# Sharing the magnitude scan of the next batch between VectorE and ScalarE, with per-slot semaphores and adjusted scaling limits

A Trainium2 kernel in raw Bass, reviewed for correctness before it was run.

## The reference

~~~python
import numpy as np
import jax
import jax.numpy as jnp
def _softmax(x, axis=-1):
    return jax.nn.softmax(x, axis=axis)
def _gelu(x):
    return jax.nn.gelu(x, approximate=True)
def _silu(x):
    return jax.nn.silu(x)
def _sigmoid(x):
    return jax.nn.sigmoid(x)
def _layernorm(x, axis=-1, eps=1e-5):
    m = jnp.mean(x, axis=axis, keepdims=True)
    v = jnp.var(x, axis=axis, keepdims=True)
    return (x - m) / jnp.sqrt(v + eps)
def _scatter_add(tgt, idx, src, axis=0):
    return tgt.at[idx].add(src)
def _segment_sum(src, seg, n):
    return jax.ops.segment_sum(src, seg, n)
kernel_name = 'mk_conv_seq_d1_conv_nchw512_70007c'
def setup_inputs(seed: int = 0):
    np.random.seed(seed)
    _w = jnp.asarray
    def _rec_inputs():
        import jax
        import jax.numpy as jnp
        _gk = jax.random.key(seed)
        x = -9.26e-05 + 0.9999 * jax.random.normal(jax.random.fold_in(_gk, 1), (8, 512, 96, 96), jnp.float32)
        return x
    x = _rec_inputs()
    def _L0_conv_setup():
        import jax, jax.numpy as jnp
        import numpy as np
        key = jax.random.key(seed)
        ks = jax.random.split(key, 4)
        B, C, H, W = (8, 512, 96, 96)
        Cq = C // 8
        s = 1.0 / np.sqrt(C)
        return {'x': jax.random.normal(ks[0], (B, C, H, W), jnp.float32), 'Wq': jax.random.normal(ks[1], (Cq, C), jnp.float32) * s, 'bq': jnp.zeros((Cq,), jnp.float32), 'Wk': jax.random.normal(ks[2], (Cq, C), jnp.float32) * s, 'bk': jnp.zeros((Cq,), jnp.float32), 'Wv': jax.random.normal(ks[3], (C, C), jnp.float32) * s, 'bv': jnp.zeros((C,), jnp.float32), 'gamma': jnp.full((1,), 0.1, jnp.float32)}
    _L0_conv_all = _L0_conv_setup()
    _L0_conv_in = {k: v for k, v in _L0_conv_all.items() if k in ('Wq', 'bq', 'Wk', 'bk', 'Wv', 'bv', 'gamma', )}
    del _L0_conv_all
    return {
        "x": x,
        "L0_conv_Wq": _L0_conv_in["Wq"],
        "L0_conv_bq": _L0_conv_in["bq"],
        "L0_conv_Wk": _L0_conv_in["Wk"],
        "L0_conv_bk": _L0_conv_in["bk"],
        "L0_conv_Wv": _L0_conv_in["Wv"],
        "L0_conv_bv": _L0_conv_in["bv"],
        "L0_conv_gamma": _L0_conv_in["gamma"],
    }
def reference(x, L0_conv_Wq, L0_conv_bq, L0_conv_Wk, L0_conv_bk, L0_conv_Wv, L0_conv_bv, L0_conv_gamma):
    import jax
    import jax.numpy as jnp
    def _L0_conv_ref(x, Wq, bq, Wk, bk, Wv, bv, gamma):
        import jax, jax.numpy as jnp
        import numpy as np
        B, C, H, W = x.shape
        q = jnp.einsum('bchw,oc->bohw', x, Wq) + bq[None, :, None, None]
        k = jnp.einsum('bchw,oc->bohw', x, Wk) + bk[None, :, None, None]
        v = jnp.einsum('bchw,oc->bohw', x, Wv) + bv[None, :, None, None]
        eH = jnp.einsum('bchw,bcpw->bhwp', q, k)
        diag = jnp.eye(H, dtype=bool)[None, :, None, :]
        eH = jnp.where(diag, -jnp.inf, eH)
        eW = jnp.einsum('bchw,bchp->bhwp', q, k)
        att = jax.nn.softmax(jnp.concatenate([eH, eW], axis=3), axis=3)
        attH, attW = (att[..., :H], att[..., H:])
        outH = jnp.einsum('bcpw,bhwp->bchw', v, attH)
        outW = jnp.einsum('bchp,bhwp->bchw', v, attW)
        return gamma.reshape(()) * (outH + outW) + x
    def _gn(v, G=32, eps=1e-5):
        B_, C_, H_, W_ = v.shape
        g = v.reshape(B_, G, C_ // G, H_, W_)
        m = jnp.mean(g, axis=(2, 3, 4), keepdims=True)
        s = jnp.var(g, axis=(2, 3, 4), keepdims=True)
        return ((g - m) / jnp.sqrt(s + eps)).reshape(v.shape)
    def _ln_c(v, eps=1e-6):
        m = jnp.mean(v, axis=1, keepdims=True)
        s = jnp.var(v, axis=1, keepdims=True)
        return (v - m) / jnp.sqrt(s + eps)
    def _ln_t(v, eps=1e-5):
        m = jnp.mean(v, axis=-1, keepdims=True)
        s = jnp.var(v, axis=-1, keepdims=True)
        return (v - m) / jnp.sqrt(s + eps)
    def _to_tokens(v):
        B_, C_, H_, W_ = v.shape
        return v.reshape(B_, C_, H_ * W_).transpose(0, 2, 1)
    def _from_tokens(t, like):
        B_, C_, H_, W_ = like.shape
        return t.transpose(0, 2, 1).reshape(B_, C_, H_, W_)
    x = _L0_conv_ref(x, L0_conv_Wq, L0_conv_bq, L0_conv_Wk, L0_conv_bk, L0_conv_Wv, L0_conv_bv, L0_conv_gamma)
    return x
_drawn_inputs = setup_inputs
def setup_inputs(seed=0):
    import zlib
    import numpy as np
    out = dict(_drawn_inputs(seed))
    spreads = {'L0_conv_bq': (0.0, 0.377), 'L0_conv_bk': (0.0, 0.8), 'L0_conv_bv': (0.0, 0.8)}
    factors = {}
    for name, (base, spread) in spreads.items():
        noise = np.random.default_rng([zlib.crc32(name.encode()), seed]).standard_normal(out[name].shape)
        drawn = base * np.exp(spread * noise) if base else spread * noise
        out[name] = jnp.asarray(drawn.astype(out[name].dtype))
    for name, factor in factors.items():
        out[name] = (out[name] * factor).astype(out[name].dtype)
    return out
~~~

## The kernel before

This version passed the check below.

Parts that the change does not touch are left out, as marked.

~~~python
from contextlib import ExitStack
import concourse.bass as bass
from concourse import mybir
F32 = mybir.dt.float32
F16 = mybir.dt.float16
BF16 = mybir.dt.bfloat16
I32 = mybir.dt.int32
ALU = mybir.AluOpType
ACT = mybir.ActivationFunctionType
AX_X = mybir.AxisListType.X
RMAX = bass.bass_isa.ReduceOp.max
P = 128
EXPONENT = 0x7F800000
TOP = 2.0 ** 14
TINY = 2.0 ** -40
MASKED = -1e38
ROW, COL = 0, 1
def criss_cross_attention(nc, x, wqkT, wvT, bqk, bv, gamma, out):
    B, C, H, W = x.shape
    L = H
    assert H == W and C % P == 0 and L <= P
    HW = H * W
    CT = C // P
    CQ = wqkT.shape[1] // 2
    assert 2 * CQ == P
    BLK = 256
    PT = BLK // P
    NB = HW // BLK
    assert BLK % P == 0 and NB % 2 == 0
    SUBS = PT + 1
    ITEMS = NB * SUBS
    G = 4
    NG = L // G
    NP = NG // 2
    PAIRS = 2 * NP
    TT = 2
    TP = CT // TT
    HALF = 2 * NG * TT
    GROUPS = TP * HALF
    VU = 6
    LOADS = GROUPS // TT
    assert LOADS % VU == 0 and CT % TT == 0
    CH = 2 * G * W
    NCH = HW // CH
    SCW = 1536
    SCAN = HW * CT // SCW
    NXT = 2
    AHEAD = 2
    OUTS = 3
    V_OUT = 3
    QK_PIECES = 8
    HEAD = 20
    STATS = 6
    TURN = 10
    S_ITEMS = HEAD + NP + STATS
    T_ITEMS = ITEMS - S_ITEMS
    DEAL = (T_ITEMS - TURN) // 2
    assert T_ITEMS == 2 * DEAL + TURN
    RES_LAG = 2
    STORE_LAG = 14
    PROLOGUE_LAG = 4
    PROLOGUE_SCAN = 4 + 3 * (SCAN - 1) + PROLOGUE_LAG
# ... lines 63 to 67 left out
    vT = nc.dram_tensor("v_pixel_major", [B, HW, CT * 2 * P], F16, kind="Internal").ap()
# ... lines 69 to 72 left out
    qk = nc.dram_tensor("qk_halves", [B, 2, P, HW], F16, kind="Internal").ap()
    qk_store = qk.rearrange("b a p n -> b p a n")
    base = [(nc.sbuf_base + 63) // 64 * 64]
    def place(name, shape, dt, at=None):
        size = 1
        for n in shape[1:]:
            size *= n
        size *= 2 if dt in (BF16, F16) else 4
        where = base[0] if at is None else at
        t = nc.alloc_sbuf_tensor_at(name, shape, dt, offset=where)
        if at is None:
            step = 64 if size >= 64 else 32
            base[0] += (size + step - 1) // step * step
        return t, where
    acc0, acc0_at = place("acc0", [P, HW], F32)
# ... lines 88 to 91 left out
    k_lo, _ = place("k_lo", [P, HW], F16, at=acc1_at)
    x_next = [place(f"x_next{s}", [P, SCW], F32, at=acc1_at + 2 * HW + s * SCW * 4)[0] for s in range(NXT)]
    at = acc1_at + 2 * HW + NXT * SCW * 4
    njoint, _ = place("njoint", [L, L], F32, at=at)
    shift, _ = place("shift", [L, 2, L], F32, at=at + L * 4)
    scaled, _ = place("scaled", [L, 2, L], F32, at=at + 3 * L * 4)
    factor_rowT, _ = place("factor_rowT", [L, L], F32, at=at + 5 * L * 4)
    assert 2 * HW + NXT * SCW * 4 + 6 * L * 4 <= 4 * HW
    prob_row, prob_row_at = place("prob_row", [L, L, L], F32)
    prob_col, prob_col_at = place("prob_col", [L, L, L], F32)
# ... lines 102 to 107 left out
    FIRST = 6
    x_first = [place(f"x_first{k}", [P, SCW], F32, at=prob_col_at + k * SCW * 4)[0] for k in range(FIRST)]
    assert FIRST * SCW * 4 <= L * L * 4 and SCAN % FIRST == 0 and SCAN % NXT == 0
    wqk_hi, _ = place("wqk_hi", [P, CT, P], F16)
    wqk_lo, _ = place("wqk_lo", [P, CT, P], F16)
# ... lines 113 to 134 left out
    wmax, _ = place("wmax", [P, 3], F32)
    xmax_blk, _ = place("xmax_blk", [P, SCAN], F32)
    xmax_own, _ = place("xmax_own", [P, 1], F32)
    xmax, _ = place("xmax", [P, 1], F32)
    bound, _ = place("bound", [P, 3], F32)
    floor2, _ = place("floor2", [P, 3], F32)
    unscale, _ = place("unscale", [P, 3], F32)
# ... lines 142 to 144 left out
    S_FACTOR, O_FACTOR, SCALE_QK, SCALE_V, SCALE_X, BIAS_QK, EVAC_QK, EVAC_V = range(8)
# ... lines 146 to 150 left out
    with ExitStack() as ctx:
        pair = [ctx.enter_context(nc.psum_tensor(f"banks{2 * k}{2 * k + 1}", [P, 2, 512], F32)) for k in range(4)]
        bank = [pair[k // 2][:, k % 2, :] for k in range(8)]
        def sem(name):
            return ctx.enter_context(nc.semaphore(name))
        weights_loaded = sem("weights_loaded")
        ident_zero = sem("ident_zero")
        consts_set = sem("consts_set")
        const_chain = sem("const_chain")
        wmax_own_ready = sem("wmax_own_ready")
        wmax_ready = sem("wmax_ready")
        w_scale_chain = sem("w_scale_chain")
        w_hi_ready = sem("w_hi_ready")
        weights_split = sem("weights_split")
        waits_carried = sem("waits_carried")
        x_first_loaded = [sem(f"x_first_loaded{k}") for k in range(FIRST)]
        x_first_seen = sem("x_first_seen")
        x_next_loaded = [sem(f"x_next_loaded{s}") for s in range(NXT)]
        x_next_seen = sem("x_next_seen")
        xmax_own_ready = sem("xmax_own_ready")
        xmax_ready = sem("xmax_ready")
        scale_chain = sem("scale_chain")
        att_saved = sem("att_saved")
        proj_ready = sem("proj_ready")
        att_ready = sem("att_ready")
        x_loaded = [sem(f"x_loaded{s}") for s in range(2)]
        x_hi_ready = sem("x_hi_ready")
        x_split = sem("x_split")
        v_mm = sem("v_mm")
        v_hi_ready = sem("v_hi_ready")
        v_ready = sem("v_ready")
        v_stored = [sem(f"v_stored{k}") for k in range(V_OUT)]
        qk_mm = sem("qk_mm")
        qk_evac = sem("qk_evac")
# ... lines 185 to 213 left out
        CHAIN = 7
        LINKS = 5
        ROUNDS = {"v": NB * PT // V_OUT, "x": NB // 2, "load": LOADS // VU}
# ... lines 217 to 219 left out
        T_BANK = 6
# ... lines 221 to 228 left out
        def wait_alone(eng, semaphore, value):
            eng.wait_ge(semaphore, value)
            eng.sem_inc(waits_carried, 1)
        def group_at(i):
            return i // HALF, (COL, ROW)[i // (NG * TT) % 2], i // TT % NG, i % TT
# ... lines 234 to 239 left out
        def pair_at(p):
            return (ROW, p) if p < NP else (COL, p - NP)
        def scan_at_pair(p):
            return range(p * SCAN // PAIRS, (p + 1) * SCAN // PAIRS)
        def groups_after(k, items):
            if not items:
# ... lines 246 to 252 left out
        def _(sp):
            for k in range(V_OUT):
                sp.sem_inc(v_stored[k], 16)
            for s in range(2):
                sp.sem_inc(qk_stored[s], 16)
            for tt in range(TT):
                for c in range(NCH):
                    sp.sem_inc(out_stored[tt][c], 16)
            sp.dma_start(wqk_raw[:, :, :], wqkT.rearrange("(t c) o -> c t o", c=P)).then_inc(weights_loaded, 16)
            sp.dma_start(wv_raw[:, :, :], wvT.rearrange("(t c) o -> c t o", c=P)).then_inc(weights_loaded, 16)
            sp.dma_start(bqk_col[:, :], bqk.rearrange("(c u) -> c u", u=1)).then_inc(weights_loaded, 16)
            with nc.allow_non_contiguous_dma(reason="a few columns of constants"):
                sp.dma_start(bv_col[:, :], bv.rearrange("(t c) -> c t", c=P)).then_inc(weights_loaded, 16)
                sp.dma_start(gamma_col[:, :], gamma.rearrange("(a u) -> a u", u=1).broadcast_to([P, 1])).then_inc(
                    weights_loaded, 16
                )
            def load_next(batch, scan, c):
                sp.wait_ge(x_next_seen, scan * SCAN + c + 1)
                for w in range(0, SCW, SCW // 2):
                    sp.dma_start(
                        x_next[c % NXT][:, w:w + SCW // 2], x_scan[batch, :, c * SCW + w:c * SCW + w + SCW // 2]
                    ).then_inc(x_next_loaded[c % NXT], 16)
            def load_qk(b):
                for s in range(2):
                    wait_alone(sp, qk_stored[s], (b + 1) * (ROUNDS["x"] * 16) + 16)
                for tt in range(TT):
                    for c in range(NCH):
                        wait_alone(sp, out_stored[tt][c], b * (TP * 16) + 16)
                for piece in range(QK_PIECES):
                    c = piece * 2 // QK_PIECES
                    px = slice(piece * HW // QK_PIECES, (piece + 1) * HW // QK_PIECES)
                    sp.dma_start(q_both[0:CQ, px], qk[b, 0, 0:CQ, px]).then_inc(qk_loaded[c], 16)
                    sp.dma_start(q_both[CQ:P, px], qk[b, 1, 0:CQ, px]).then_inc(qk_loaded[c], 16)
                    sp.dma_start(k_hi[0:CQ, px], qk[b, 0, CQ:P, px]).then_inc(qk_loaded[c], 16)
                    sp.dma_start(k_hi[CQ:P, px], qk[b, 0, CQ:P, px]).then_inc(qk_loaded[c], 16)
                    sp.dma_start(k_lo[0:CQ, px], qk[b, 1, CQ:P, px]).then_inc(qk_loaded[c], 16)
                    sp.dma_start(k_lo[CQ:P, px], qk[b, 1, CQ:P, px]).then_inc(qk_loaded[c], 16)
            def load_v(b, n):
                tp, o, h, _ = group_at(n * TT)
                u = n % VU
                if n >= VU:
                    sp.wait_ge(o_mm, b * GROUPS + (n - VU + 1) * TT + ONE0)
                sp.dma_start(
                    v_in[u][:, :, :, :, :].rearrange("p s y a c -> p s (y a c)"),
                    vT_load[o][b, tp, :, h * G:(h + 1) * G, :],
                ).then_inc(v_loaded[u], 16)
            def store_chunk(b, g):
                tp, o, h, tt = group_at(g)
                px = slice(h // 2 * CH, (h // 2 + 1) * CH)
                sp.wait_ge(res_added[tt][h // 2], b * (TP * 16) + tp * 16 + 16)
                sp.dma_start(out_acc[b, tp * TT + tt, :, px], acc[tt][:, px]).then_inc(out_stored[tt][h // 2], 16)
            def batch(b, items):
                load_qk(b)
                if items:
                    for c in range(NXT):
                        load_next((b + 2) % B, b + 1, c)
                for t in range(V_OUT):
                    wait_alone(sp, v_stored[t], (b + 1) * (ROUNDS["v"] * 16) + 16)
                wait_alone(sp, o_mm, b * GROUPS + ONE0)
                for n in range(VU):
                    load_v(b, n)
                for p in range(PAIRS):
                    if items:
                        for c in scan_at_pair(p):
                            if c + NXT < SCAN:
                                load_next((b + 2) % B, b + 1, c + NXT)
                for g in range(GROUPS):
                    tp, o, h, tt = group_at(g)
                    if tt and g // TT + VU < LOADS:
                        load_v(b, g // TT + VU)
                    if g % HALF >= STORE_LAG:
                        tp, o, h, tt = group_at(g - STORE_LAG)
                        if o == ROW and h % 2:
                            store_chunk(b, g - STORE_LAG)
                    if g % HALF == HALF - 1:
                        for last in range(g - STORE_LAG + 1, g + 1):
                            if group_at(last)[2] % 2:
                                store_chunk(b, last)
            with sp.Fori(0, SCAN // FIRST) as i:
                for k in range(FIRST):
                    sp.wait_ge(x_first_seen, i * FIRST + k + 1)
                    sp.dma_start(
                        x_first[k][:, :], x_scan[0, :, bass.ds((i * FIRST + k) * SCW, SCW)]
                    ).then_inc(x_first_loaded[k], 16)
            for c in range(SCAN):
                load_next(1, 0, c)
            with sp.Fori(0, B - 1) as b:
                batch(b, True)
            batch(B - 1, False)
            for tt in range(TT):
                for c in range(NCH):
                    sp.wait_ge(out_stored[tt][c], B * (TP * 16) + 16)
        @block.gpsimd
        def _(pool):
            pool.sem_inc(qk_ready, QK_READY0)
            nc.gpsimd.memset(ident[:, :], 0.0).then_inc(ident_zero, 1)
            nc.gpsimd.memset(diag_bf[:, :, :], 0.0).then_inc(ident_zero, 1)
# ... lines 350 to 363 left out
            pool.wait_ge(wmax_ready, 1)
            def reduce_xmax(scan):
                wait_alone(pool, xmax_own_ready, scan + 1)
                nc.gpsimd.partition_all_reduce(xmax[:, :], xmax_own[:, :], P, RMAX).then_inc(xmax_ready, 1)
                wait_alone(pool, xmax_ready, scan + 1)
            def low_qk(m, n):
                pool.wait_ge(qk_hi_ready, m * NB + n + 1)
# ... lines 371 to 373 left out
            def item(m, i):
                n, sub = divmod(i, SUBS)
                if sub == 0 and n > 0:
                    low_qk(m, n - 1)
                if sub == PT and n == NB - 1:
                    low_qk(m, n)
            def normalise(b, j):
# ... lines 381 to 396 left out
            def batch(b, items):
                LA = AHEAD + 2
# ... lines 399 to 412 left out
                for k in range(T_ITEMS if items else GROUPS):
# ... lines 414 to 417 left out
                    for g in groups_after(k, items):
                        tp, o, h, tt = group_at(g)
                        if tp == 0 and tt == 0 and g // TT + LA < 2 * NG:
                            normalise(b, g // TT + LA)
                        if g % HALF >= RES_LAG:
                            tp, o, h, tt = group_at(g - RES_LAG)
                            if o == ROW and h % 2:
                                add_residual(b, g - RES_LAG)
                        if g % HALF == HALF - 1:
                            for last in range(g - RES_LAG + 1, g + 1):
                                add_residual(b, last)
            reduce_xmax(0)
            for i in range(ITEMS):
                item(0, i)
                if i == PROLOGUE_SCAN + 2:
                    reduce_xmax(1)
            with pool.Fori(0, B - 1) as b:
                batch(b, True)
            batch(B - 1, False)
        @block.scalar
        def _(act):
            act.sem_inc(e_ready, E0)
            act.sem_inc(col_act, ONE0)
            act.wait_ge(w_scale_chain, 4)
            nc.scalar.activation(wqk_hi[:, :, :], wqk_raw[:, :, :], ACT.Copy, scale=w_scale[:, 0:1]).then_inc(
                w_hi_ready, 1
            )
            nc.scalar.activation(wv_hi[:, :, :], wv_raw[:, :, :], ACT.Copy, scale=w_scale[:, 1:2]).then_inc(
                w_hi_ready, 1
            )
            def load_block(m, n):
                act.wait_ge(x_split, m * NB + n - 2 + SPLIT0 + 1)
                act.dma_start(x_raw[n % 2][:, :, :], x_blk[m % B, :, :, n * BLK:(n + 1) * BLK]).then_inc(
                    x_loaded[n % 2], 16
                )
            def store_v(m, n, j):
                tile = n * PT + j
                k = tile % V_OUT
                act.wait_ge(v_ready, m * (NB * PT) + tile + 1 + V_READY0)
                act.dma_start(
                    vT[m, n * BLK + j * P:n * BLK + (j + 1) * P, :],
                    v_out[k][:, :, :, :].rearrange("p t a c -> p (t a c)"),
                ).then_inc(v_stored[k], 16)
            def store_qk(m, n):
                act.wait_ge(qk_ready, m * NB + n + 1 + QK_READY0)
                px = slice(n * BLK, (n + 1) * BLK)
                act.dma_start(qk_store[m, :, :, px], qk_pair[n % 2][:, :, :]).then_inc(qk_stored[n % 2], 16)
            def split_hi(m, n):
                if n == 0:
                    wait_alone(act, proj_ready, m + 1)
                act.wait_ge(x_loaded[n % 2], m * (ROUNDS["x"] * 16) + (n // 2 + 1) * 16)
                act.wait_ge(qk_mm, m * NB + n - 2 + QK_MM0 + 1)
                nc.scalar.activation(
                    x_hi[n % 2][:, :, :], x_raw[n % 2][:, :, :], ACT.Copy, scale=proj[:, SCALE_X:SCALE_X + 1]
                ).then_inc(x_hi_ready, 1)
            def high_v(m, n, j):
                tile = n * PT + j
                k = tile % V_OUT
                act.wait_ge(v_mm, m * (NB * PT) + tile + 1)
                act.wait_ge(v_stored[k], m * (ROUNDS["v"] * 16) + (tile // V_OUT) * 16 + 16)
                nc.scalar.activation(
                    v_out[k][:, :, 0, :], bank[tile % 2][:, :].rearrange("p (t c) -> p t c", t=CT), ACT.Copy,
                    scale=proj[:, EVAC_V:EVAC_V + 1],
                ).then_inc(v_hi_ready, 1)
            def high_qk(m, n):
                act.wait_ge(qk_evac, m * NB + n + 1 + ONE0)
                act.wait_ge(qk_stored[n % 2], m * (ROUNDS["x"] * 16) + (n // 2) * 16 + 16)
                nc.scalar.copy(qk_pair[n % 2][:, 0, :], qk_f32[:, :]).then_inc(qk_hi_ready, 1)
            def item(m, i):
                n, sub = divmod(i, SUBS)
                if sub == 0:
                    if n > 0:
                        high_qk(m, n - 1)
                    if n + 1 < NB:
                        split_hi(m, n + 1)
                if sub < PT:
                    high_v(m, n, sub)
                if sub > 0:
                    store_v(m, n, sub - 1)
                if sub == 1 and n > 0:
                    store_qk(m, n - 1)
                if i == 1:
# ... lines 500 to 508 left out
            def exp_pair(b, p):
                o, q = pair_at(p)
                n = b * PAIRS + p
                act.wait_ge(nmax_ready, n + 1)
                for g in range(G):
                    strip = slice((q * 2 + 1) * G + g, (q * 2 + 1) * G + g + 1)
# ... lines 515 to 518 left out
                    )
                act.wait_ge(s_shifted, n + 1)
                strips = slice(q * 2 * G, q * 2 * G + G)
                nc.scalar.activation(prob[o][:, strips, :], prob[o][:, strips, :], ACT.Exp).then_inc(e_ready, 1)
            def high_parts(b, j):
                o, h = strips_at(j)
                act.wait_ge(pT_ready, b * (2 * NG) + j + 1)
                nc.scalar.activation(
                    parts[o][:, h * G:(h + 1) * G, 0, :], strip_bank[T_BANK + j % 2][:, :, :], ACT.Copy, scale=TOP
                ).then_inc(p_hi_ready, 1)
            def evacuate_column(b, g):
                tp, o, h, tt = group_at(g)
                if h == 0 and tp == 0:
                    wait_alone(act, s_ready, (b + 1) * PAIRS)
                if h == 0 and tp > 0:
                    for c in range(NCH):
                        wait_alone(act, out_stored[tt][c], b * (TP * 16) + tp * 16 + 16)
                act.wait_ge(o_mm, b * GROUPS + g + 1 + ONE0)
                nc.scalar.activation(
                    acc_strips[tt][COL][:, h * G:(h + 1) * G, :], out_bank[g % OUTS], ACT.Identity,
                    scale=att[:, O_FACTOR:O_FACTOR + 1], bias=gbv_col[:, tp * TT + tt:tp * TT + tt + 1],
                ).then_inc(col_act, 1)
            def batch(b, items):
                wait_alone(act, att_ready, b + 1)
                for k in range(HEAD):
                    if items:
                        item(b + 1, k)
                for p in range(PAIRS):
                    if items and p < NP:
                        item(b + 1, HEAD + p)
                    exp_pair(b, p)
                for k in range(STATS):
                    if k == 2:
                        act.wait_ge(shift_ready, b + 1)
                        nc.scalar.activation(scaled[:, :, :], shift[:, :, :], ACT.Exp).then_inc(shift_exp, 1)
                    if items:
                        item(b + 1, HEAD + NP + k)
                for j in range(AHEAD):
                    high_parts(b, j)
                for k in range(T_ITEMS if items else GROUPS):
                    if items:
                        item(b + 1, S_ITEMS + k)
                    for g in groups_after(k, items):
                        tp, o, h, tt = group_at(g)
                        if tp == 0 and tt == 0 and g // TT + AHEAD < 2 * NG:
                            high_parts(b, g // TT + AHEAD)
                        if o == COL and tt == 0:
                            evacuate_column(b, g)
                if items:
                    split_hi(b + 2, 0)
            for n in range(2):
                load_block(0, n)
            split_hi(0, 0)
            for i in range(ITEMS):
                item(0, i)
            split_hi(1, 0)
            with act.Fori(0, B - 1) as b:
                batch(b, True)
            batch(B - 1, False)
        @block.vector
        def _(dve):
            dve.sem_inc(x_first_seen, FIRST)
            dve.sem_inc(x_next_seen, NXT)
            dve.sem_inc(v_ready, V_READY0)
            dve.sem_inc(qk_evac, ONE0)
            dve.sem_inc(x_split, SPLIT0)
            dve.sem_inc(row_added, ONE0)
            dve.sem_inc(col_dve, ONE0)
            dve.sem_inc(p_ready, P0)
            dve.wait_ge(weights_loaded, 5 * 16)
            nc.vector.tensor_scalar(gbv_col[:, :], bv_col[:, :], gamma_col[:, 0:1], None, ALU.mult).then_inc(
                const_chain, 1
            )
            for k, src in enumerate((wqk_raw[:, :, :], wv_raw[:, :, :])):
                nc.vector.tensor_reduce(
                    bound[:, k:k + 1], src, mybir.AxisListType.XY, ALU.max, apply_absolute_value=True
                ).then_inc(const_chain, 1)
            nc.vector.tensor_reduce(wmax_own[:, 2:3], bqk_col[:, :], AX_X, ALU.max, apply_absolute_value=True)
            dve.wait_ge(const_chain, 3)
            nc.vector.tensor_scalar(wmax_own[:, 0:2], bound[:, 0:2], float(C), None, ALU.mult).then_inc(
                wmax_own_ready, 1
            )
# ... lines 601 to 603 left out
            dve.wait_ge(wmax_ready, 1)
            w_step(1, nc.vector.tensor_scalar(w_floor2[:, :], wmax[:, 0:2], TINY, None, ALU.max))
            w_step(2, nc.vector.tensor_scalar(
                w_floor2[:, :].bitcast(I32), w_floor2[:, :].bitcast(I32), EXPONENT, None, ALU.bitwise_and
            ))
            w_step(3, nc.vector.tensor_scalar(w_unscale[:, :], w_floor2[:, :], 1.0 / TOP, None, ALU.mult))
            w_step(4, nc.vector.reciprocal(w_scale[:, :], w_unscale[:, :]))
            dve.wait_ge(w_hi_ready, 2)
            nc.vector.scalar_tensor_tensor(
                out=wqk_lo[:, :, :], in0=wqk_raw[:, :, :], scalar=w_scale[:, 0:1], in1=wqk_hi[:, :, :],
                op0=ALU.mult, op1=ALU.subtract,
            ).then_inc(weights_split, 1)
            nc.vector.scalar_tensor_tensor(
                out=wv_lo[:, :, :], in0=wv_raw[:, :, :], scalar=w_scale[:, 1:2], in1=wv_hi[:, :, :],
                op0=ALU.mult, op1=ALU.subtract,
            ).then_inc(weights_split, 1)
            def make_scales(scan, has_earlier=True):
                def step(k, ins):
                    ins.then_inc(scale_chain, 1)
                    dve.wait_ge(scale_chain, scan * CHAIN + k)
                dve.wait_ge(xmax_ready, scan + 1)
                nc.vector.tensor_scalar(bound[:, 1:2], xmax[:, :], wmax[:, 1:2], TINY, ALU.mult, ALU.max)
                nc.vector.tensor_scalar(bound[:, 2:3], xmax[:, :], TINY, None, ALU.max)
                step(1, nc.vector.tensor_scalar(bound[:, 0:1], xmax[:, :], wmax[:, 0:1], wmax[:, 2:3], ALU.mult, ALU.add))
                step(2, nc.vector.tensor_scalar(bound[:, 0:1], bound[:, 0:1], TINY, None, ALU.max))
                step(3, nc.vector.tensor_scalar(
                    floor2[:, :].bitcast(I32), bound[:, :].bitcast(I32), EXPONENT, None, ALU.bitwise_and
                ))
                step(4, nc.vector.tensor_scalar(unscale[:, :], floor2[:, :], 1.0 / TOP, None, ALU.mult))
                step(5, nc.vector.reciprocal(scales_next[:, SCALE_QK:SCALE_X + 1], unscale[:, :]))
                nc.vector.scalar_tensor_tensor(
                    out=scales_next[:, EVAC_QK:EVAC_V + 1], in0=scales_next[:, SCALE_QK:SCALE_V + 1],
                    scalar=unscale[:, 2:3], in1=w_unscale[:, :], op0=ALU.mult, op1=ALU.mult,
                )
                nc.vector.tensor_scalar(
                    scales_next[:, BIAS_QK:BIAS_QK + 1], bqk_col[:, :], scales_next[:, SCALE_QK:SCALE_QK + 1], None,
                    ALU.mult,
                )
                nc.vector.tensor_scalar(
                    scales_next[:, S_FACTOR:S_FACTOR + 1], unscale[:, 0:1], unscale[:, 0:1], None, ALU.mult
                )
                step(6, nc.vector.tensor_scalar(
                    scales_next[:, O_FACTOR:O_FACTOR + 1], unscale[:, 1:2], gamma_col[:, 0:1], 1.0 / TOP,
                    ALU.mult, ALU.mult,
# ... lines 648 to 678 left out
            def item(m, i):
                n, sub = divmod(i, SUBS)
                if sub == 1 and n + 1 < NB:
                    split_lo(m, n + 1)
                if sub < PT:
# ... lines 684 to 693 left out
            def score_pair(b, p):
# ... lines 695 to 698 left out
                nc.vector.tensor_reduce(
                    nmax[o][:, both].rearrange("p (u g) -> p u g", u=2), pair_strips[p % 2], AX_X, ALU.max,
                    negate=True,
                ).then_inc(nmax_raw, 1)
# ... lines 703 to 705 left out
                nc.vector.tensor_scalar(
                    nmax[o][:, both], nmax[o][:, both], att[0:L, S_FACTOR:S_FACTOR + 1], None, ALU.mult
                ).then_inc(nmax_ready, 1)
                dve.wait_ge(nmax_ready, n + 1)
# ... lines 710 to 721 left out
            def evacuate_column(b, g):
                tp, o, h, tt = group_at(g)
                if h == 0 and tp == 0:
                    wait_alone(dve, s_ready, (b + 1) * PAIRS)
                    wait_alone(dve, factor_row_ready, b + 1)
                if h == 0 and tp > 0:
                    for c in range(NCH):
                        wait_alone(dve, out_stored[tt][c], b * (TP * 16) + tp * 16 + 16)
# ... lines 730 to 734 left out
            def add_row(b, g):
                tp, o, h, tt = group_at(g)
                if h == 0 and tt == 0:
                    wait_alone(dve, col_act, b * (TP * NG) + (tp + 1) * NG + ONE0)
                if h == 0 and tt == 1:
                    wait_alone(dve, col_dve, b * (TP * NG) + (tp + 1) * NG + ONE0)
                dve.wait_ge(o_mm, b * GROUPS + g + 1 + ONE0)
                a = acc_strips[tt][ROW][:, h * G:(h + 1) * G, :]
                nc.vector.scalar_tensor_tensor(
                    out=a, in0=out_bank[g % OUTS], scalar=att[:, O_FACTOR:O_FACTOR + 1], in1=a,
                    op0=ALU.mult, op1=ALU.add,
                ).then_inc(row_added, 1)
            def see_next(scan, c):
                if c == 0:
                    wait_alone(dve, xmax_own_ready, scan + 1)
                dve.wait_ge(x_next_loaded[c % NXT], scan * (SCAN // NXT * 32) + (c // NXT + 1) * 32)
                nc.vector.tensor_reduce(
                    xmax_blk[:, c:c + 1], x_next[c % NXT][:, :], AX_X, ALU.max, apply_absolute_value=True
                ).then_inc(x_next_seen, 1)
            def see_all(scan):
                wait_alone(dve, x_next_seen, (scan + 1) * SCAN + NXT)
                nc.vector.tensor_reduce(xmax_own[:, :], xmax_blk[:, :], AX_X, ALU.max).then_inc(xmax_own_ready, 1)
            def joint(b):
                link = b * LINKS
                dve.wait_ge(stats_T, b + 1)
                row_nmax, row_esum = stat[0], stat[1]
                nc.vector.tensor_tensor(njoint[:, :], row_nmax, nmax[COL][:, :], ALU.min).then_inc(dve_chain, 1)
                dve.wait_ge(dve_chain, link + 1)
                nc.vector.tensor_tensor(shift[:, ROW, :], njoint[:, :], row_nmax, ALU.subtract)
                nc.vector.tensor_tensor(shift[:, COL, :], njoint[:, :], nmax[COL][:, :], ALU.subtract).then_inc(
                    shift_ready, 1
                )
            def factors(b):
                link = b * LINKS
                row_esum = stat[1]
                dve.wait_ge(shift_exp, b + 1)
# ... lines 771 to 786 left out
            def batch(b, items):
                wait_alone(dve, row_added, b * (GROUPS // 2) + ONE0)
                wait_alone(dve, col_act, b * (TP * NG) + ONE0)
                wait_alone(dve, proj_ready, b + 2)
                nc.vector.tensor_copy(att[:, :], att_next[:, :]).then_inc(att_ready, 1)
                dve.wait_ge(att_ready, b + 1)
                for k in range(HEAD):
                    if items:
                        item(b + 1, k)
                for p in range(PAIRS):
                    if items and p < NP:
                        item(b + 1, HEAD + p)
                    score_pair(b, p)
                    if items:
                        for c in scan_at_pair(p):
                            see_next(b + 1, c)
                for k in range(STATS):
                    if k == 0:
                        sum_even(b, PAIRS - 1)
                    if k == 1:
                        joint(b)
                    if k == 2:
                        factors(b)
                    if k == 3:
                        factor_row(b)
                        if items:
                            see_all(b + 1)
                    if items:
                        item(b + 1, HEAD + NP + k)
                for j in range(AHEAD):
                    low_parts(b, j)
                for k in range(T_ITEMS if items else GROUPS):
# ... lines 819 to 822 left out
                    for g in groups_after(k, items):
                        tp, o, h, tt = group_at(g)
                        if tp == 0 and tt == 0 and g // TT + AHEAD < 2 * NG:
                            low_parts(b, g // TT + AHEAD)
                        if o == ROW:
# ... lines 828 to 830 left out
                if items:
                    use_scales(b + 2)
                    split_lo(b + 2, 0)
            with dve.Fori(0, SCAN // FIRST) as i:
                for k in range(FIRST):
                    dve.wait_ge(x_first_loaded[k], i * 16 + 16)
                    nc.vector.tensor_reduce(
                        xmax_blk[:, bass.ds(i * FIRST + k, 1)], x_first[k][:, :], AX_X, ALU.max,
                        apply_absolute_value=True,
                    ).then_inc(x_first_seen, 1)
            dve.wait_ge(x_first_seen, SCAN + FIRST)
            nc.vector.tensor_reduce(xmax_own[:, :], xmax_blk[:, :], AX_X, ALU.max).then_inc(xmax_own_ready, 1)
            make_scales(0, False)
            use_scales(0, False)
            split_lo(0, 0)
            for i in range(ITEMS):
                item(0, i)
                c, late = divmod(i - 4 - PROLOGUE_LAG, 3)
                if late == 0 and 0 <= c < SCAN:
                    see_next(0, c)
                if i == PROLOGUE_SCAN + 1:
                    see_all(0)
                if i == ITEMS - 4:
                    make_scales(1)
            use_scales(1)
            split_lo(1, 0)
            with dve.Fori(0, B - 1) as b:
                batch(b, True)
            batch(B - 1, False)
        @block.tensor
        def _(pe):
            pe.sem_inc(qk_mm, QK_MM0)
            pe.sem_inc(o_mm, ONE0)
            pe.wait_ge(weights_split, 2)
            pe.wait_ge(consts_set, 3)
# ... lines 866 to 872 left out
            def item(m, i):
                n, sub = divmod(i, SUBS)
                s = n % 2
                if sub == 0:
# ... lines 877 to 918 left out
            def attend(b, i):
                tp, o, h, tt = group_at(i)
                if tp == 0 and tt == 0:
                    pe.wait_ge(p_ready, b * (2 * NG) + i // TT + 1 + P0)
                load = i // TT
# ... lines 924 to 976 left out
def kernel(x, L0_conv_Wq, L0_conv_bq, L0_conv_Wk, L0_conv_bk, L0_conv_Wv, L0_conv_bv, L0_conv_gamma):
# ... lines 978 to 989 left out
    args = [
        nc.dram_tensor(n, a.shape, mybir.dt.from_np(a.dtype), kind="ExternalInput").ap() for n, a in arrays.items()
    ]
    out = nc.dram_tensor("out", arrays["x"].shape, F32, kind="ExternalOutput").ap()
# ... lines 994 to 996 left out
~~~

## The change

The scan that bounds |x| for the next batch ran wholly on VectorE; the change gives the odd chunks to ScalarE. ScalarE runs an in-place `ACT.Abs` and takes the sum from `accum_out` as an upper bound of the chunk's maximum, which suffices because the result only picks a power-of-two scale. `x_next_seen` becomes one semaphore per slot, so that each engine reports its own slot. The mask constant and the lower limit of the q/k bound are moved so that masked scores stay finite and very negative under the larger scales.

~~~diff
--- before.py
+++ after.py
@@ -12,9 +12,9 @@
 P = 128
 EXPONENT = 0x7F800000
 TOP = 2.0 ** 14
 TINY = 2.0 ** -40
-MASKED = -1e38
+MASKED = -1e30
 ROW, COL = 0, 1
 def criss_cross_attention(nc, x, wqkT, wvT, bqk, bv, gamma, out):
     B, C, H, W = x.shape
     L = H
@@ -165,9 +165,9 @@
         waits_carried = sem("waits_carried")
         x_first_loaded = [sem(f"x_first_loaded{k}") for k in range(FIRST)]
         x_first_seen = sem("x_first_seen")
         x_next_loaded = [sem(f"x_next_loaded{s}") for s in range(NXT)]
-        x_next_seen = sem("x_next_seen")
+        x_next_seen = [sem(f"x_next_seen{s}") for s in range(NXT)]
         xmax_own_ready = sem("xmax_own_ready")
         xmax_ready = sem("xmax_ready")
         scale_chain = sem("scale_chain")
         att_saved = sem("att_saved")
@@ -266,9 +266,9 @@
                 sp.dma_start(gamma_col[:, :], gamma.rearrange("(a u) -> a u", u=1).broadcast_to([P, 1])).then_inc(
                     weights_loaded, 16
                 )
             def load_next(batch, scan, c):
-                sp.wait_ge(x_next_seen, scan * SCAN + c + 1)
+                sp.wait_ge(x_next_seen[c % NXT], scan * (SCAN // NXT) + c // NXT + 1)
                 for w in range(0, SCW, SCW // 2):
                     sp.dma_start(
                         x_next[c % NXT][:, w:w + SCW // 2], x_scan[batch, :, c * SCW + w:c * SCW + w + SCW // 2]
                     ).then_inc(x_next_loaded[c % NXT], 16)
@@ -436,8 +436,9 @@
             batch(B - 1, False)
         @block.scalar
         def _(act):
             act.sem_inc(e_ready, E0)
+            act.sem_inc(x_next_seen[1], 1)
             act.sem_inc(col_act, ONE0)
             act.wait_ge(w_scale_chain, 4)
             nc.scalar.activation(wqk_hi[:, :, :], wqk_raw[:, :, :], ACT.Copy, scale=w_scale[:, 0:1]).then_inc(
                 w_hi_ready, 1
@@ -478,8 +479,15 @@
                 nc.scalar.activation(
                     v_out[k][:, :, 0, :], bank[tile % 2][:, :].rearrange("p (t c) -> p t c", t=CT), ACT.Copy,
                     scale=proj[:, EVAC_V:EVAC_V + 1],
                 ).then_inc(v_hi_ready, 1)
+            def see_next(scan, c):
+                if c == 1:
+                    wait_alone(act, xmax_own_ready, scan + 1)
+                act.wait_ge(x_next_loaded[1], scan * (SCAN // NXT * 32) + (c // NXT + 1) * 32)
+                nc.scalar.activation(
+                    x_next[1][:, :], x_next[1][:, :], ACT.Abs, accum_out=xmax_blk[:, c:c + 1]
+                ).then_inc(x_next_seen[1], 1)
             def high_qk(m, n):
                 act.wait_ge(qk_evac, m * NB + n + 1 + ONE0)
                 act.wait_ge(qk_stored[n % 2], m * (ROUNDS["x"] * 16) + (n // 2) * 16 + 16)
                 nc.scalar.copy(qk_pair[n % 2][:, 0, :], qk_f32[:, :]).then_inc(qk_hi_ready, 1)
@@ -546,8 +554,12 @@
                 for p in range(PAIRS):
                     if items and p < NP:
                         item(b + 1, HEAD + p)
                     exp_pair(b, p)
+                    if items:
+                        for c in scan_at_pair(p):
+                            if c % 2 == 1:
+                                see_next(b + 1, c)
                 for k in range(STATS):
                     if k == 2:
                         act.wait_ge(shift_ready, b + 1)
                         nc.scalar.activation(scaled[:, :, :], shift[:, :, :], ACT.Exp).then_inc(shift_exp, 1)
@@ -570,16 +582,19 @@
                 load_block(0, n)
             split_hi(0, 0)
             for i in range(ITEMS):
                 item(0, i)
+                c, late = divmod(i - 4 - PROLOGUE_LAG, 3)
+                if late == 0 and 0 <= c < SCAN and c % 2 == 1:
+                    see_next(0, c)
             split_hi(1, 0)
             with act.Fori(0, B - 1) as b:
                 batch(b, True)
             batch(B - 1, False)
         @block.vector
         def _(dve):
             dve.sem_inc(x_first_seen, FIRST)
-            dve.sem_inc(x_next_seen, NXT)
+            dve.sem_inc(x_next_seen[0], 1)
             dve.sem_inc(v_ready, V_READY0)
             dve.sem_inc(qk_evac, ONE0)
             dve.sem_inc(x_split, SPLIT0)
             dve.sem_inc(row_added, ONE0)
@@ -624,9 +639,9 @@
                 dve.wait_ge(xmax_ready, scan + 1)
                 nc.vector.tensor_scalar(bound[:, 1:2], xmax[:, :], wmax[:, 1:2], TINY, ALU.mult, ALU.max)
                 nc.vector.tensor_scalar(bound[:, 2:3], xmax[:, :], TINY, None, ALU.max)
                 step(1, nc.vector.tensor_scalar(bound[:, 0:1], xmax[:, :], wmax[:, 0:1], wmax[:, 2:3], ALU.mult, ALU.add))
-                step(2, nc.vector.tensor_scalar(bound[:, 0:1], bound[:, 0:1], TINY, None, ALU.max))
+                step(2, nc.vector.tensor_scalar(bound[:, 0:1], bound[:, 0:1], 1.0, None, ALU.max))
                 step(3, nc.vector.tensor_scalar(
                     floor2[:, :].bitcast(I32), bound[:, :].bitcast(I32), EXPONENT, None, ALU.bitwise_and
                 ))
                 step(4, nc.vector.tensor_scalar(unscale[:, :], floor2[:, :], 1.0 / TOP, None, ALU.mult))
@@ -749,11 +764,12 @@
                     wait_alone(dve, xmax_own_ready, scan + 1)
                 dve.wait_ge(x_next_loaded[c % NXT], scan * (SCAN // NXT * 32) + (c // NXT + 1) * 32)
                 nc.vector.tensor_reduce(
                     xmax_blk[:, c:c + 1], x_next[c % NXT][:, :], AX_X, ALU.max, apply_absolute_value=True
-                ).then_inc(x_next_seen, 1)
+                ).then_inc(x_next_seen[0], 1)
             def see_all(scan):
-                wait_alone(dve, x_next_seen, (scan + 1) * SCAN + NXT)
+                for s in range(NXT):
+                    wait_alone(dve, x_next_seen[s], (scan + 1) * (SCAN // NXT) + 1)
                 nc.vector.tensor_reduce(xmax_own[:, :], xmax_blk[:, :], AX_X, ALU.max).then_inc(xmax_own_ready, 1)
             def joint(b):
                 link = b * LINKS
                 dve.wait_ge(stats_T, b + 1)
@@ -798,9 +814,10 @@
                         item(b + 1, HEAD + p)
                     score_pair(b, p)
                     if items:
                         for c in scan_at_pair(p):
-                            see_next(b + 1, c)
+                            if c % 2 == 0:
+                                see_next(b + 1, c)
                 for k in range(STATS):
                     if k == 0:
                         sum_even(b, PAIRS - 1)
                     if k == 1:
@@ -845,9 +862,9 @@
             split_lo(0, 0)
             for i in range(ITEMS):
                 item(0, i)
                 c, late = divmod(i - 4 - PROLOGUE_LAG, 3)
-                if late == 0 and 0 <= c < SCAN:
+                if late == 0 and 0 <= c < SCAN and c % 2 == 0:
                     see_next(0, c)
                 if i == PROLOGUE_SCAN + 1:
                     see_all(0)
                 if i == ITEMS - 4:
~~~

## The check

The check is the build for the chip, then a run in the instruction-level simulator with its race detector on. The run must end, and the outputs must be finite and agree with the reference within bounds. The ways it can end:

A. it passes
B. a data race: two accesses to the same memory (SBUF, PSUM or DRAM) that nothing orders, a PSUM bank conflict among them
C. a semaphore race: a wait that different increments can meet, or an increment or clear that is not ordered with a wait and can change what the wait sees
D. deadlock or hang: instructions wait on each other for ever, whether the build finds the cycle, the simulator stops, or the run times out
E. NaN or inf turns up in an output or on the way
F. wrong values: finite, but they differ from the reference by more than the check allows
G. a read of memory that was never written or still holds another tile's data, or an access out of bounds
H. the build refuses the kernel: no space, an operand or instruction that the hardware rules do not allow, or a check of the builder such as low-precision accumulation
I. the chip stops the program with an error

## The review, before the run

Sizes: HW = 9216, CT = 4, SCW = 1536, so SCAN = 24 and SCAN // NXT = 12. PAIRS = 24, so `scan_at_pair(p)` is the single chunk p. ITEMS = 108.

**x_next_seen.** Slot 0 gets 1 from `dve.sem_inc(x_next_seen[0], 1)` and 12 per scan from VectorE. Slot 1 gets 1 from `act.sem_inc(x_next_seen[1], 1)` and 12 per scan from ScalarE. Each has one incrementing engine.
- `load_next` waits for `scan * (SCAN // NXT) + c // NXT + 1`. Chunks 0 and 1 pass on the seed, chunk 2 needs chunk 0 seen, and scan 1 starts at 13.
- `see_all` waits for `(scan + 1) * (SCAN // NXT) + 1`, which is 13 after scan 0. Exact.

**x_next_loaded.** Two half-chunk DMAs give 32 per chunk. ScalarE waits for `scan * 384 + (c // NXT + 1) * 32`. The slot is not refilled until the activation has incremented, so no later DMA can meet an earlier wait.

**xmax_blk.** ScalarE writes odd columns and VectorE even ones, on disjoint bytes. VectorE reads all columns in `see_all` after waiting on both slots. Overwriting in the next scan is held by `if c == 1: wait_alone(act, xmax_own_ready, scan + 1)`. The first scan gives 1 and `see_all(0)` gives 2, as needed. Chunk 1 is the first odd chunk, so one wait covers the scan.

**x_next[1] over acc1.** ScalarE now writes this region in place. VectorE's later column evacuation into acc1 follows `see_all`, which waits on slot 1. In the other direction, SP waits on every `out_stored` before the first `load_next` of a batch, and ScalarE waits for that load. ScalarE's own evacuation takes only `tt == 0`, which is acc0.

**Deadlock.** ScalarE now depends on SP's `x_next` loads, which is a new edge.
- Load c waits for chunk c-2, and SP order also puts it behind load c-1 and so behind chunk c-3. Those were seen after earlier pairs on both engines.
- Before chunk 2, SP waits on v and qk stores of batch b, issued by items that ScalarE finished in the previous batch. The first VU v loads do not wait on attention of the current batch.
- In the prologue ScalarE sees chunk 23 at i = 77, and VectorE waits for it at i = 78. ScalarE needs nothing from VectorE beyond item 77.
- In STATS, `see_all` at k == 3 needs only the chunk after `exp_pair(23)`. `joint` comes before it, and ScalarE's shift exp comes after that chunk.

**Numerics.** This deserves the least trust. `accum_out` gives a sum, about 1536 × 0.8 ≈ 1230, with a maximum near 1310, instead of about 5.
- It still bounds the maximum, so fp16 cannot overflow. x is scaled by 16.
- The q/k bound is about 1310 × 97 ≈ 127000, so unscale is 4 or 8 and S_FACTOR 16 or 64.
- At scale 0.25 or 0.125 the fp16 low parts are mostly subnormal. Their spacing is 2^-24, so the error of q is at most about 2^-22 absolute, near fp32. Flushing subnormals would cost about 1e-3 in a score and about 1e-4 in the output after gamma = 0.1.
- With the old -1e38, S_FACTOR 16 would overflow fp32. With -1e30 it is -1.6e31, and exp gives 0. The new limit 1.0 keeps S_FACTOR at or above 2^-28, where a masked score is still about -4e21.
- Batch 0 keeps VectorE's true maximum from `x_first`.

**Instruction forms.** An activation with the default bias already occurs in `ACT.Exp`, and Abs is a filler function of every shipped set according to the Trainium skill's ScalarE page. The accumulator output is fp32. The increment sits on the accumulating activation itself, so it should cover both writes. The omitted lines hide whether that exact form was used before.

No new memory is allocated and no PSUM bank is touched by the scan.

Chances: A 0.81, B 0.04, C 0.02, D 0.03, E 0.02, F 0.05, G 0.01, H 0.02, I 0.00.

Forecast: A

## The result

The version passed the check. It also gave the right result on a Trainium2 chip.

## An earlier try

An earlier version of this change produced NaN or inf:

~~~text
NonfiniteError: dt.float32@banks45_set+512:[[1024, 96], [1, 96]]_scaled_and_biased has 96 nonfinite elements, 1.0416666666666665%
~~~

From that version to this one:

~~~diff
--- before.py
+++ after.py
@@ -7,19 +7,19 @@
 I32 = mybir.dt.int32
 ALU = mybir.AluOpType
 ACT = mybir.ActivationFunctionType
 AX_X = mybir.AxisListType.X
 RMAX = bass.bass_isa.ReduceOp.max
 P = 128
 EXPONENT = 0x7F800000
 TOP = 2.0 ** 14
 TINY = 2.0 ** -40
-MASKED = -1e38
+MASKED = -1e30
 ROW, COL = 0, 1
 def criss_cross_attention(nc, x, wqkT, wvT, bqk, bv, gamma, out):
     B, C, H, W = x.shape
     L = H
     assert H == W and C % P == 0 and L <= P
     HW = H * W
     CT = C // P
     CQ = wqkT.shape[1] // 2
     assert 2 * CQ == P
@@ -634,19 +634,19 @@
             ).then_inc(weights_split, 1)
             def make_scales(scan, has_earlier=True):
                 def step(k, ins):
                     ins.then_inc(scale_chain, 1)
                     dve.wait_ge(scale_chain, scan * CHAIN + k)
                 dve.wait_ge(xmax_ready, scan + 1)
                 nc.vector.tensor_scalar(bound[:, 1:2], xmax[:, :], wmax[:, 1:2], TINY, ALU.mult, ALU.max)
                 nc.vector.tensor_scalar(bound[:, 2:3], xmax[:, :], TINY, None, ALU.max)
                 step(1, nc.vector.tensor_scalar(bound[:, 0:1], xmax[:, :], wmax[:, 0:1], wmax[:, 2:3], ALU.mult, ALU.add))
-                step(2, nc.vector.tensor_scalar(bound[:, 0:1], bound[:, 0:1], TINY, None, ALU.max))
+                step(2, nc.vector.tensor_scalar(bound[:, 0:1], bound[:, 0:1], 1.0, None, ALU.max))
                 step(3, nc.vector.tensor_scalar(
                     floor2[:, :].bitcast(I32), bound[:, :].bitcast(I32), EXPONENT, None, ALU.bitwise_and
                 ))
                 step(4, nc.vector.tensor_scalar(unscale[:, :], floor2[:, :], 1.0 / TOP, None, ALU.mult))
                 step(5, nc.vector.reciprocal(scales_next[:, SCALE_QK:SCALE_X + 1], unscale[:, :]))
                 nc.vector.scalar_tensor_tensor(
                     out=scales_next[:, EVAC_QK:EVAC_V + 1], in0=scales_next[:, SCALE_QK:SCALE_V + 1],
                     scalar=unscale[:, 2:3], in1=w_unscale[:, :], op0=ALU.mult, op1=ALU.mult,
                 )
~~~

## Why

**The earlier try.** It stopped on `banks45_set+512:[[1024, 96], [1, 96]]_scaled_and_biased`, with 96 nonfinite elements. The pattern is 96 × 96 = 9216, and 96 of those is as many as one element per row, which is the count of a masked diagonal; the message does not give their positions. The next version differs only in `MASKED` and in the lower limit of `bound[:, 0:1]`, so the ScalarE scan was already present.

The numbers agree. `accum_out` gives a sum, so a chunk's |x| bound grows from about 5 to about 1300. The q/k bound becomes about 127000, by the review's estimate. `floor2` keeps only its power of two, 65536 or 131072 depending on which side it falls. Dividing by 2^14 gives `unscale` of 4 or 8, and `S_FACTOR` is its square, 16 or 64. Then -1e38 × 16 = -1.6e39, outside fp32, whereas -1e30 × 64 = -6.4e31.

Batch 0 takes its scales from VectorE's true maximum over `x_first`. There `S_FACTOR` is far below 1 and -1e38 is safe. The overflow therefore belongs to a later batch, although the message names none. The message is about the value after scale and bias. Whether the earlier version's final output would have been wrong was not run; the Trainium skill's ScalarE page gives 0 for exp of minus infinity.

**The two constants belong together.** With -1e30 and the old `TINY` limit, the smallest `unscale` is 2^-54 and `S_FACTOR` is 2^-108. A masked score would shrink to about -0.003 and no longer mask. The limit `1.0` keeps `S_FACTOR` at 2^-28 or more, so the mask stays below -3e21. These inputs never come near that limit, so that half is arithmetic, not run. At the other end -1e30 overflows once the floored bound reaches 2^29.

**The sum as a bound.** All terms of `ACT.Abs` are non-negative, so their fp32 sum cannot fall below the largest. A bound that is too large costs fp16 range but cannot overflow the fp16 values it scales, and the passing comparison shows that the loss is within bounds.

**Slot reuse.** `load_next` waits on `x_next_seen[c % NXT]` for `scan * (SCAN // NXT) + c // NXT + 1`. Each slot has one seed and 12 increments per scan, all from one engine. Keeping the single counter would have been the small slip. In the loop, the load of chunk 15 would then wait for any 14 chunks of the scan, and nothing printed stops VectorE's increment for chunk 14 from completing that count while ScalarE still reads chunk 13 in slot 1. SP would then overwrite it (not run). The opposite case is ordered: ScalarE reaches chunk c after `exp_pair(c)`, which waits on `nmax_ready` from the `score_pair(c)` that VectorE runs after its chunk c-1.

**xmax_blk.** `see_all` waits on both slots for `(scan + 1) * (SCAN // NXT) + 1`. The increment sits on the accumulating activation. The next scan's writes wait on `xmax_own_ready`, VectorE at `c == 0` and ScalarE at `c == 1`. The second wait states that order directly. For the first loop batch the printed code also orders it by a longer path: VectorE's `make_scales(1)` waits on `xmax_ready`, which follows `xmax_own_ready`, before VectorE raises the `att_ready` that ScalarE waits on.

**Progress.** In the prologue ScalarE sees chunk 23 at i = 77, and VectorE calls `see_all(0)` at i = 78. In the loop, chunk c is loaded once chunk c-2 was seen, after an earlier pair on the same engine.

**Not settled.** No printed value shows the actual `S_FACTOR`. The omitted lines hide how the mask enters the scores. The passing run does not show how much precision the fp16 low parts lost.

## On a chip

The result states that this version also gave the right result on a Trainium2 chip, so the accumulator form and the coarser fp16 split held there for these inputs. Nothing shown says how many chip runs were made, so rare timings of the new ScalarE-to-VectorE handoff rest on the semaphores in the code. Inputs that would reach the `1.0` limit are untried.

## The review in hindsight

The forecast was right. The deciding step was to carry the sum through to the scale factor: "unscale is 4 or 8 and S_FACTOR 16 or 64", and then "With the old -1e38, S_FACTOR 16 would overflow fp32". That is the mechanism the earlier try points to, found from the printed code before the run. It also explains why the mask constant moves in a change that looks to be about sharing a scan.

The semaphore counts hold: one seed per slot, 12 increments per scan, and 13 as the first `see_all` value. The two guards on `xmax_blk` are also read correctly.

A small gap is that only the lower end of the general range was worked out, the 2^-28 from the limit 1.0. The upper end, where -1e30 overflows again, was not stated, although these inputs are far from it. The worry about fp16 subnormals was an estimate; the pass shows that the loss was tolerable, not how large it was.

## What to carry to other kernels

When an exact statistic is replaced by a looser bound, follow the bound through every scale derived from it and multiply those scales by each large constant, the mask above all. A mask that is scaled after it is applied needs checking at both ends: it must not overflow at the largest scale, and it must still mask at the smallest. When one engine's work is split between two, check that no wait can be met by the other engine's increment; here each slot has one reading engine and its own counter.
